# A change to a kernel

A Trainium2 kernel in Tile for eight cores. Each change is traced through the code before it is run; then its result is given, and at the end why.

## The inputs

From the reference program:

~~~python
kernel_name = 'mk_conv_preact_d2_conv_nhwc96_ab3936'
~~~

The reference program's inputs, by name, type and shape, before any split over the cores:

~~~text
x: bfloat16 [16, 64, 64, 96]
L0_conv_W1: bfloat16 [384, 96]
L0_conv_b1: bfloat16 [384]
L0_conv_W2: bfloat16 [96, 384]
L0_conv_b2: bfloat16 [96]
L0_conv_coef: bfloat16 [384, 3]
L1_conv_W_in: bfloat16 [384, 96]
L1_conv_conv_w: bfloat16 [192, 3]
L1_conv_conv_b: bfloat16 [192]
L1_conv_W_x: bfloat16 [38, 192]
L1_conv_W_dt: bfloat16 [192, 6]
L1_conv_b_dt: bfloat16 [192]
L1_conv_A_log: bfloat16 [192, 16]
L1_conv_D: bfloat16 [192]
L1_conv_W_out: bfloat16 [96, 192]
~~~

## The kernel

This version passes the check below. Parts that the changes do not touch are left out, as marked.

~~~python
import numpy as np
import concourse.bass as bass
import concourse.tile as tile
from concourse import mybir
BF = mybir.dt.bfloat16
F32 = mybir.dt.float32
AF = mybir.ActivationFunctionType
OP = mybir.AluOpType
H = W = 64
C = 96
L = H * W
HID = 384
NH, NW = 97, 98
NWH = NW // 2
DI, NS, DTR = 192, 16, 6
KP = 512
NCH = L // (2 * KP)
WCOL = L // 2 + 4
def input_shard_spec():
    return {"x": (("core_a", "core_b", "hbm"), None, None, None)}
def _up(n):
    k = np.arange(-32, 33)
    a = 2 * np.pi * (np.arange(n)[:, None] / n - np.arange(64)[None, :] / 64)
    return np.cos(a[:, :, None] * k).sum(-1) / 64
def _down(n):
    k = np.arange(-32, 33)
    r = np.where(np.abs(k) == 32, 0.5, 1.0)
    a = 2 * np.pi * (np.arange(64)[:, None] / 64 - np.arange(n)[None, :] / n)
    return (np.cos(a[:, :, None] * k) * r).sum(-1) / n
def _tables():
    cols, parts = {}, []
    def put(name, a):
        t = np.zeros((128, a.shape[1]), np.float32)
        t[: a.shape[0]] = a
        cols[name] = (sum(p.shape[1] for p in parts), a.shape[1])
        parts.append(t)
# ... lines 37 to 49 left out
def kernel(tc, ins, outs):
    nc = tc.nc
    V, S, G, PE, SP = nc.vector, nc.scalar, nc.gpsimd, nc.tensor, nc.sync
# ... lines 53 to 57 left out
    with ExitStack() as es:
        const = es.enter_context(tc.sbuf_pool(name="const", bufs=1))
        big = es.enter_context(tc.sbuf_pool(name="big", bufs=1))
        wk = es.enter_context(tc.sbuf_pool(name="wk", bufs=2))
        ps = es.enter_context(tc.psum_pool(name="ps", bufs=1))
        dram = es.enter_context(tc.tile_pool(name="dram", bufs=1, space=bass.MemoryType.DRAM))
        nbuf = {"A": 2, "B": 2, "Y": 2, "M": 2}
        def bank(tag, name="bk"):
            return ps.tile([128, 512], F32, name=name + tag, tag=tag, bufs=nbuf[tag])
        class Cyc:
            def __init__(self, tags):
                self.tags, self.i = tags, 0
            def __call__(self):
                self.i += 1
                return bank(self.tags[self.i % len(self.tags)])
        xws = {}
        def load_x(b):
            t = big.tile([64, 64, C], BF, name="xw%d" % b, tag="Y")
            for q in range(4):
                SP.dma_start(out=t[:, q * 16 : (q + 1) * 16, :], in_=ins["x"][b, q * 16 : (q + 1) * 16].rearrange("h w c -> w h c"))
            xws[b] = t
        load_x(0)
        tb = const.tile([128, tab.shape[1]], BF, name="tb")
        G.dma_start(out=tb[:], in_=tabd[:, :])
        gmt = const.tile([C, C], F32, name="gmt")
        SP.dma_start(out=gmt[:], in_=gmd[:, :])
        def T(name):
            o, n = cols[name]
            return tb[:, o : o + n]
        ident = T("ident")
        raw = big.tile([128, 2, WCOL], BF, name="raw", tag="dl1_1")
        rawf = raw[:].rearrange("p a b -> p (a b)")
        used = [0]
        def ld(parts, dims, src, eng=None, p0=0):
            n = int(np.prod(dims))
            v = rawf[p0 : p0 + parts, used[0] : used[0] + n]
            used[0] += n
            if len(dims) > 1:
                v = v.rearrange("p (a b) -> p a b", b=dims[-1])
            (eng or SP).dma_start(out=v, in_=src)
            return v
        def tmp(parts, dims):
            n = int(np.prod(dims))
            v = rawf[0:parts, used[0] : used[0] + n]
            used[0] += n
            return v.rearrange("p (a b) -> p a b", b=dims[-1]) if len(dims) > 1 else v
# ... lines 104 to 107 left out
        b1r = const.tile([C + 1, HID], BF, name="b1r")
        S.dma_start(out=b1r[C : C + 1, :], in_=ins["L0_conv_b1"][None, :])
# ... lines 110 to 115 left out
        def ldvec(name, src, n):
            t = const.tile([128, 2, n], BF, name=name + "b")
            SP.dma_start(out=t[:, 0, :], in_=src[0:128])
            SP.dma_start(out=t[0:64, 1, :], in_=src[128:192])
            SP.dma_start(out=t[64:128, 1, :], in_=src[128:192])
            f = const.tile([128, 2, n], F32, name=name)
            V.tensor_copy(f[:], t[:])
            return f
        convb = ldvec("convb", ins["L1_conv_conv_b"][:, None], 1)
        bdt = ldvec("bdt", ins["L1_conv_b_dt"][:, None], 1)
        Dv = ldvec("Dv", ins["L1_conv_D"][:, None], 1)
        Al = ldvec("Al", ins["L1_conv_A_log"], NS)
        cyc = Cyc(["M", "A", "M", "A", "A", "B"])
        def tr(out, in_, n_in, scale=None):
            t = cyc()
            f = in_.shape[-1]
            PE.matmul(t[0:f, 0:n_in], in_, ident[0:n_in, 0:n_in], start=True, stop=True)
            V.tensor_copy(out, t[0:f, 0:n_in])
        coff = const.tile([128, 3, 3], F32, name="coff")
        V.tensor_copy(coff[:], coef[:])
        b1f = const.tile([128, 3], F32, name="b1f")
        V.tensor_copy(b1f[:], b1c[:])
        b2f = const.tile([C, 1], F32, name="b2f")
        V.tensor_copy(b2f[:], b2c[:])
        w1T = const.tile([C, HID], BF, name="w1T")
        w2T = tmp(128, [3, C])
        w2c1 = tmp(128, [3, C])
        w2c2 = const.tile([128, 3, C], BF, name="w2c2")
        for t in range(3):
            tr(w1T[:, t * 128 : (t + 1) * 128], W1[:, t, :], 128)
            tr(w2T[:, t, :], W2[:, t * 128 : (t + 1) * 128], C)
            V.tensor_scalar(w2c1[:, t, :], w2T[:, t, :], coff[:, t, 1:2], None, OP.mult)
            V.tensor_scalar(w2c2[:, t, :], w2T[:, t, :], coff[:, t, 2:3], None, OP.mult)
        v0 = const.tile([128, 3], BF, name="v0")
        v0f = const.tile([128, 3], F32, name="v0f")
        V.tensor_tensor(v0f[:], coff[:, :, 1], b1f[:], OP.mult)
        V.tensor_tensor(v0[:], v0f[:], coff[:, :, 0], OP.add)
        pm = cyc()
        for t in range(3):
            PE.matmul(pm[0:C, 0:C], W1[:, t, :], w2c1[:, t, :], start=(t == 0), stop=(t == 2))
        Mt = const.tile([C, C], BF, name="Mt")
# ... lines 157 to 160 left out
        cst0 = const.tile([C, 1], F32, name="cst0")
        V.tensor_tensor(cst0[:], pm[0:C, 0:1], b2f[:], OP.add)
        mhalf = const.tile([C, 1], F32, name="mhalf")
        V.memset(mhalf[:], -0.5)
        def group_norm(st, b, tag):
            mv = wk.tile([C, 2], F32, name="mv")
            V.bn_aggr(mv[:], st[:])
            m2 = wk.tile([C, 2], F32, name="m2")
            V.tensor_copy(m2[:, 0:1], mv[:, 0:1])
            V.scalar_tensor_tensor(m2[:, 1:2], mv[:, 0:1], mv[:, 0:1], mv[:, 1:2], OP.mult, OP.add)
            yield
            pg = bank("M")
            PE.matmul(pg[0:C, 0:2], gmt[:], m2[:], start=True, stop=True)
            g = wk.tile([C, 2], F32, name="gg")
            S.copy(g[:], pg[0:C, 0:2])
            yield
            va = wk.tile([C, 2], F32, name="va")
            V.tensor_tensor(va[:, 0:1], g[:, 0:1], g[:, 0:1], OP.mult)
            V.tensor_tensor(va[:, 1:2], g[:, 1:2], va[:, 0:1], OP.subtract)
            ad = big.tile([C, 2], F32, name="ad%s%d" % (tag, b))
            V.tensor_scalar(va[:, 0:1], va[:, 1:2], 1e-5, None, OP.add)
            yield
            G.tensor_tensor(ad[:, 0:1], va[:, 0:1], mhalf[:], OP.pow)
            yield
            V.scalar_tensor_tensor(ad[:, 1:2], g[:, 0:1], -1.0, ad[:, 0:1], OP.mult, OP.mult)
            return ad
        x1s, xns = {}, {}
        def evac(i, out, in_):
            if i % 2 == 0:
                S.copy(out, in_)
            else:
                V.tensor_copy(out, in_)
        zts = []
        for i in range(2):
            z = big.tile([C + 1, 5 * NH], BF, name="zt%d" % i)
            G.memset(z[C : C + 1, :], 1.0)
            zts.append(z)
        def stage0(b, bk, both_ev):
            ev = (lambda i, o, n: evac(i, o, n)) if both_ev else (lambda i, o, n: S.copy(o, n))
            xT = big.tile([C, L], BF, name="xT", tag="xT")
            xwT = big.tile([64, C, H], BF, name="xwT%d" % b, tag="xP")
            st = wk.tile([C, 8, 6], F32, name="st")
            for q in range(8):
                if b not in xws:
                    load_x(b)
                xw = xws[b]
# ... lines 207 to 209 left out
                for h in range(8):
                    PE.matmul(t[0:C, h * 64 : (h + 1) * 64], xw[:, q * 8 + h, :], ident[0:64, 0:64], start=True, stop=True)
                ev(q, xT[:, q * 512 : (q + 1) * 512], t[0:C, :])
                yield
                V.bn_stats(st[:, q, :], xT[:, q * 512 : (q + 1) * 512])
            Y = big.tile([128, NWH, C], BF, name="Y", tag="Y")
            uw = T("uw")
            for c0 in range(0, C, 10):
                n = min(10, C - c0)
                t = bk()
                for c in range(c0, c0 + n):
# ... lines 221 to 223 left out
                yield
            ad = yield from group_norm(st, b, "g")
            w1s = big.tile([C + 1, HID], BF, name="w1s%d" % b)
            V.tensor_scalar(w1s[0:C, :], w1T[:], ad[:, 0:1], None, OP.mult)
            db = wk.tile([C, 1], BF, name="db")
            V.tensor_copy(db[:], ad[:, 1:2])
# ... lines 230 to 233 left out
            Ms = big.tile([C, C], BF, name="Ms%d" % b)
            V.tensor_scalar(Ms[:], Mt[:], ad[:, 0:1], None, OP.mult)
            t = bk()
            PE.matmul(t[0:C, 0:1], Mt[:], db[:], start=True, stop=True)
            cst = big.tile([C, 1], F32, name="cst%d" % b)
            V.tensor_tensor(cst[:], t[0:C, 0:1], cst0[:], OP.add)
            yield
            P = big.tile([NH, C, NW], BF, name="P", tag="xP")
# ... lines 242 to 244 left out
            def up(j):
                hf, i0 = jobs[j]
                n = min(5, NWH - i0)
                t = bk()
                for i in range(n):
                    PE.matmul(t[0:C, i * NH : (i + 1) * NH], Y[:, i0 + i, :], uh[hf], start=True, stop=True)
                Z = zts[j % 2]
                ev(1, Z[0:C, 0 : n * NH], t[0:C, 0 : n * NH])
            def one(j):
                n = min(5, NWH - jobs[j][1])
                sqs[j] = sq = wk.tile([128, 3, 5 * NH], BF, name="sq")
                for ht in range(3):
                    t = bk()
                    PE.matmul(t[:, 0 : n * NH], w1s[:, ht * 128 : (ht + 1) * 128], zts[j % 2][:, 0 : n * NH], start=True, stop=True)
                    S.activation(sq[:, ht, 0 : n * NH], t[:, 0 : n * NH], AF.Square)
                    yield
            def two(j):
                hf, i0 = jobs[j]
                n = min(5, NWH - i0)
                sq = sqs.pop(j)
                t = bk()
                for i in range(n):
                    for ht in range(3):
                        PE.matmul(t[0:NH, i * C : (i + 1) * C], sq[:, ht, i * NH : (i + 1) * NH], w2c2[:, ht, :], start=(ht == 0), stop=(ht == 2))
                w0 = hf * NWH + i0
                ev(1, P[:, :, w0 : w0 + n], t[0:NH, 0 : n * C].rearrange("p (w c) -> p c w", c=C))
# ... lines 271 to 279 left out
            R = big.tile([NW, H, C], BF, name="R", tag="Y")
# ... lines 281 to 287 left out
            x1 = big.tile([C, L + 8], BF, name="x1_%d" % b)
            st = wk.tile([C, 8, 6], F32, name="st")
# ... lines 290 to 302 left out
            xn = big.tile([C, L + 2], BF, name="xn", tag="xT")
# ... lines 304 to 316 left out
        cwf = const.tile([96, 2, 3], F32, name="cwf")
        V.tensor_copy(cwf[:], cw[:])
        WcT = const.tile([C, 3, 320], BF, name="WcT")
        WzT = const.tile([C, 320], BF, name="WzT")
        for w in (WcT[:, :, 128:192], WcT[:, :, 256:320], WzT[:, 128:192], WzT[:, 256:320]):
            G.memset(w, 0.0)
        def w2(w, ph):
            return w[:, 192 - 64 * ph : 320 - 64 * ph]
        def trw(w, t, in_):
            if t == 0:
                tr(w[:, 0:96], in_, 96)
            else:
                x_ = cyc()
                PE.matmul(x_[0:96, 0:96], in_, ident[0:96, 0:96], start=True, stop=True)
                V.tensor_copy(w[:, 96:128], x_[0:96, 0:32])
                V.tensor_copy(w[:, 192:256], x_[0:96, 32:96])
        for t in range(2):
            for k in range(3):
                wsc = wk.tile([96, C], BF, name="wsc")
# ... lines 336 to 341 left out
        def both(out, lhs_of, rhs):
            n = rhs.shape[-1]
            t = cyc()
            PE.matmul(t[:, 0:n], lhs_of(0, 128), rhs, start=True, stop=True)
            V.tensor_copy(out[:, 0, :], t[:, 0:n])
            t = cyc()
            PE.matmul(t[0:64, 0:n], lhs_of(128, 192), rhs, start=True, stop=True)
            PE.matmul(t[64:128, 0:n], lhs_of(128, 192), rhs, start=True, stop=True)
            V.tensor_copy(out[:, 1, :], t[:, 0:n])
        Wd = const.tile([128, 2, 320], BF, name="Wd")
# ... lines 352 to 354 left out
        def phases(src, n, name):
            t = const.tile([128, 2, n], BF, name=name)
            V.memset(t[:], 0.0)
            for ph in range(2):
                r = slice(64 * ph, 64 * ph + 64)
                V.tensor_copy(t[r, ph, :], src[r, 1, :])
            return t
        WdP = phases(Wd, 320, "WdP")
        WxT = const.tile([128, 2, 38], BF, name="WxT")
        both(WxT, lambda a, b: Wx[:, a:b], ident[0:38, 0:38])
        WoT = const.tile([128, 2, C], BF, name="WoT")
        both(WoT, lambda a, b: Wout[:, a:b], ident[0:C, 0:C])
        WoP = phases(WoT, C, "WoP")
        WB = const.tile([128, 2, 128], BF, name="WB")
        WC = const.tile([128, 2, 128], BF, name="WC")
# ... lines 370 to 372 left out
        WBP, WCP = phases(WB, 128, "WBP"), phases(WC, 128, "WCP")
        Ae = const.tile([128, 2, NS], F32, name="Ae")
        S.activation(Ae[:], Al[:], AF.Exp)
        Aneg = const.tile([128, 2, NS], BF, name="Aneg")
        V.tensor_scalar(Aneg[:], Ae[:], -1.0, None, OP.mult)
        selA = const.tile([128, 128, NS], BF, name="selA")
        V.tensor_tensor(selA[:], ident[:, :, None].to_broadcast([128, 128, NS]), Aneg[:, 0, None, :].to_broadcast([128, 128, NS]), OP.mult)
        two_i = wk.tile([128, 64], BF, name="two_i", bufs=1)
        V.tensor_tensor(two_i[:], ident[:, 0:64], ident[:, 64:128], OP.add)
        selP = const.tile([128, 64, NS], BF, name="selP")
        V.tensor_tensor(selP[:], two_i[:, :, None].to_broadcast([128, 64, NS]), Aneg[:, 1, None, :].to_broadcast([128, 64, NS]), OP.mult)
        Ag = const.tile([128, 24], BF, name="Ag")
        SP.dma_start(out=Ag[:], in_=ins["L1_conv_A_log"].rearrange("(g d) n -> (d n) g", d=8))
        Agf = const.tile([128, 24], F32, name="Agf")
        S.activation(Agf[:], Ag[:], AF.Exp)
        Acol = const.tile([128, 24], F32, name="Acol")
        V.tensor_scalar(Acol[:], Agf[:], -1.0, None, OP.mult)
        dD = const.tile([128, 2, 128], BF, name="dD")
        for h in range(2):
            V.tensor_scalar(dD[:, h, :], ident, Dv[:, h, 0:1], None, OP.mult)
        for _ in s0:
            pass
        mam = {}
        chain = [None]
        manual = [False]
        ublast = [None]
        def prelude(b, bk, bk3):
            xn = xns[b]
            a1 = {n: big.tile([128, 2, WCOL], BF, name=n + "1_%d" % b) for n in ("xc", "dl")}
            a2 = {n: big.tile([128, WCOL], BF, name=n + "2_%d" % b) for n in ("xc", "dl")}
            mam[b] = (a1, a2)
            for n in ("xc", "dl"):
                V.memset(a1[n][:, :, 0:2], 0.0)
                V.memset(a2[n][:, 0:2], 0.0)
            def off(ph, c):
                return (c * KP + 1) if ph == 0 else (c * KP + 2)
            def mv(ph, c, k):
                s = 2 * c * KP + ph + k
                return xn[:, s : s + 2 * KP - 1 : 2]
            def grouped(acts, mm):
                if manual[0]:
                    for f in acts:
                        f()
                    return
                after = mm
                with tc.high_priority():
                    for f in acts:
                        a_ = f()
                        if after is mm:
                            tc.add_manual_dep(a_.ins, mm.ins.name, mybir.DependencyInfo(mybir.DependencyClass.Sync, mybir.DependencyReason.DATA), reason="one table load")
                            after = chain[0]
                        if after is not None:
                            tc.add_manual_dep(a_.ins, after.ins.name, mybir.DependencyInfo(mybir.DependencyClass.NoSync, mybir.DependencyReason.DATA), reason="one table load")
                        after = a_
                chain[0] = after
            def act(dst, src, fn, bias):
                return lambda: S.activation(dst, src, fn, **({"bias": bias} if bias is not None else {}))
            def acts_of(n, fn, c, t, t2, bias):
                r = []
                for ph in range(2):
                    o = off(ph, c)
                    r.append(act(a1[n][:, ph, o : o + KP], t[ph][:, :], fn, bias[:, 0, :] if bias is not None else None))
                for ph in range(2):
                    o = off(ph, c)
                    q = slice(64 * ph, 64 * ph + 64)
                    r.append(act(a2[n][q, o : o + KP], t2[q, :], fn, bias[q, 1, :] if bias is not None else None))
                return r
            def silu(n, wts, bias, c):
                k_ = len(wts)
                t = []
                for ph in range(2):
                    t.append(bk())
                    for i, (w, k) in enumerate(wts):
                        PE.matmul(t[ph][:, :], w[:, 0:128], mv(ph, c, k), start=(i == 0), stop=(i == k_ - 1))
                    yield "hold"
                t2 = bk3()
                for i, (w, k) in enumerate(wts):
                    for ph in range(2):
                        mm = PE.matmul(t2[:, :], w2(w, ph), mv(ph, c, k), start=(i == 0 and ph == 0), stop=(i == k_ - 1 and ph == 1))
                grouped(acts_of(n, AF.Silu, c, t, t2, bias), mm)
                yield "cool"
            def wrap(n):
                V.tensor_copy(a1[n][:, 0, L // 2 + 1 : L // 2 + 2], a1[n][:, 0, 1:2])
                V.tensor_copy(a2[n][0:64, L // 2 + 1 : L // 2 + 2], a2[n][0:64, 1:2])
            def xc(c):
                yield from silu("xc", [(WcT[:, k, :], k) for k in range(3)], convb, c)
                if c == 0:
                    wrap("xc")
            def z(c):
                yield from silu("z", [(WzT[:, :], 2)], None, c)
                if c == 0:
                    wrap("z")
            def dl(c):
                t = []
                for ph in range(2):
                    t.append(bk())
                    o = off(ph, c)
                    PE.matmul(t[ph][:, :], Wd[:, 0, 0:128], a1["xc"][:, ph, o : o + KP], start=True, stop=False)
                    PE.matmul(t[ph][:, :], WdP[:, ph, 0:128], a2["xc"][:, c * KP + 1 + ph : c * KP + 1 + ph + KP], start=False, stop=True)
                    yield "hold"
                t2 = bk3()
                for ph in range(2):
                    o = off(ph, c)
                    PE.matmul(t2[:, :], w2(Wd[:, 0, :], ph), a1["xc"][:, ph, o : o + KP], start=(ph == 0), stop=False)
                    mm = PE.matmul(t2[:, :], w2(WdP[:, ph, :], ph), a2["xc"][:, c * KP + 1 + ph : c * KP + 1 + ph + KP], start=False, stop=(ph == 1))
                grouped(acts_of("dl", AF.Softplus, c, t, t2, bdt), mm)
                yield "cool"
                if c == 0:
                    wrap("dl")
            return {"xc": xc, "dl": dl, "z": z}
        dir2s = [big.tile([128, KP], BF, name="dir2_%d" % i) for i in range(2)]
        for t in dir2s:
            G.memset(t[64:128, :], 0.0)
        hcs = {b: big.tile([128, 24], F32, name="hc%d" % b) for b in range(2)}
        preps = {}
        usl, uul = slice(2, KP + 2), slice(1, KP + 1)
        def spans(c):
            k0 = c * KP
            return k0, slice(k0 + 2, k0 + 2 + KP), slice(k0 + 1, k0 + 1 + KP)
        def prep(b, c):
            a1, a2 = mam[b]
            k0, sh, un = spans(c)
            def bc(Wt, WtP, ph, sl):
                t = bank("M")
                PE.matmul(t[:, :], Wt[:, 0, :], a1["xc"][:, ph, sl], start=True, stop=False)
                PE.matmul(t[:, :], WtP[:, ph, :], a2["xc"][:, sl], start=False, stop=True)
                return t
            u1 = wk.tile([128, 2, KP + 2], BF, name="u1")
            u2 = wk.tile([128, KP + 2], BF, name="u2")
            sl = slice(k0, k0 + KP + 2)
            V.tensor_tensor(u1[:, 0, :], a1["dl"][:, 0, sl], a1["xc"][:, 0, sl], OP.mult)
            V.tensor_tensor(u1[:, 1, 1 : KP + 1], a1["dl"][:, 1, sh], a1["xc"][:, 1, sh], OP.mult)
            yield
            Bt = wk.tile([128, 2, KP], BF, name="Bt")
            Ct = wk.tile([128, 2, KP], BF, name="Ct")
            S.copy(Bt[:, 0, :], bc(WB, WBP, 0, un)[:, :])
            yield
            S.copy(Bt[:, 1, :], bc(WB, WBP, 1, sh)[:, :])
            V.tensor_tensor(u2[:], a2["dl"][:, sl], a2["xc"][:, sl], OP.mult)
            yield
            S.copy(Ct[:, 0, :], bc(WC, WCP, 0, sh)[:, :])
            yield
            S.copy(Ct[:, 1, :], bc(WC, WCP, 1, sh)[:, :])
            dp1 = wk.tile([128, KP], BF, name="dp1")
            V.tensor_tensor(dp1[:], a1["dl"][:, 0, un], a1["dl"][:, 1, sh], OP.add)
            yield
            cb = wk.tile([128, KP], BF, name="cb", bufs=1)
            V.tensor_tensor(cb[:], Ct[:, 0, :], bc(WB, WBP, 0, sh)[:, :], OP.mult)
            if c == NCH - 1:
                V.memset(Ct[:, 0, KP - 1 : KP], 0.0)
            dp2 = wk.tile([128, KP], BF, name="dp2")
            S.copy(dp2[0:64, :], a2["dl"][0:64, un])
            S.copy(dp2[64:128, :], a2["dl"][64:128, sh])
            yield
            pS = bank("M")
            PE.matmul(pS[:, :], T("eighth"), cb[:], start=True, stop=True)
            dir1 = wk.tile([128, KP], BF, name="dir1", bufs=1)
            dir2 = dir2s[c % 2]
            V.tensor_tensor(dir1[:], u1[:, 0, usl], pS[:, :], OP.mult)
            V.tensor_tensor(dir2[0:64, :], u2[0:64, usl], pS[0:64, :], OP.mult)
            preps[b, c] = (u1, u2, dp1, dp2, Bt, Ct, dir1, dir2)
            yield
        groups = [(b, c, g) for b in range(2) for c in range(NCH) for g in range(24)]
        NG = len(groups)
        gs = {}
        ygs = {}
        def at(i):
            b, c, gg = groups[i]
            a1, a2 = mam[b]
            k0, sh, un = spans(c)
            u1, u2, dp1, dp2, Bt, Ct, dir1, dir2 = preps[b, c]
            o = {"b": b, "c": c, "gg": gg, "Bt": Bt, "Ct": Ct}
            if gg < 16:
                r = slice(8 * gg, 8 * gg + 8)
                o["lS"] = selA[:, r].rearrange("p d n -> p (d n)")
                o["mS"] = dp1
                o["u"] = [(u1[r, :, 1 : KP + 1], 2)]
                o["d"] = [(a1["dl"][r, :, sh], 2)]
            else:
                g = gg - 16
                r, r2 = slice(8 * g, 8 * g + 8), slice(64 + 8 * g, 72 + 8 * g)
                o["lS"], o["mS"] = selP[:, r].rearrange("p d n -> p (d n)"), dp2
                o["u"] = [(u2[r, uul], 1), (u2[r2, usl], 1)]
                o["d"] = [(a2["dl"][r, sh], 1), (a2["dl"][r2, sh], 1)]
            return o
        def bcast(t, parts):
            for k, (src, n) in enumerate(parts):
                if n == 2:
                    for ph in range(2):
                        d = SP.dma_start(out=t[:, ph, :], in_=src[:, None, ph, :].to_broadcast([8, 16, KP]))
                else:
                    d = SP.dma_start(out=t[:, k, :], in_=src[:, None, :].to_broadcast([8, 16, KP]))
            return d
        def f_loadd(i):
            o = gs[i] = at(i)
            o["db"] = wk.tile([128, 2, KP], BF, name="dbc", bufs=3)
            bcast(o["db"], o["d"])
        def f_loadu(i):
            o = gs[i]
            o["ub"] = wk.tile([128, 2, KP], BF, name="ub", bufs=3)
            ublast[0] = bcast(o["ub"], o["u"])
        def f_exp(i):
            o = gs[i]
            t = o["tS"] = bank("A")
            PE.matmul(t[:, :], o["lS"], o["mS"][:], start=True, stop=True)
            ab = wk.tile([128, 2, KP], BF, name="ab", bufs=3)
            S.activation(ab[:], o["db"][:], AF.Exp, scale=Acol[:, o["gg"] : o["gg"] + 1])
            o["aE"], o["aO"] = ab[:, 0, :], ab[:, 1, :]
        def f_expS(i):
            o = gs[i]
            o["aS"] = wk.tile([128, KP], F32, name="aS")
            S.activation(o["aS"][:], o.pop("tS")[:, :], AF.Exp)
        def f_bb(i):
            o = gs[i]
            o["bb"] = wk.tile([128, 2, KP], BF, name="bb")
            V.tensor_tensor(o["bb"][:], o["ub"][:], o["Bt"][:], OP.mult)
        def f_m(i):
            o = gs[i]
            o["m"] = wk.tile([128, KP], BF, name="m", bufs=1)
            V.tensor_tensor(o["m"][:], o["aO"], o["bb"][:, 0, :], OP.mult)
        def f_pB(i):
            o = gs[i]
            o["pB"] = bank("B")
            PE.matmul(o["pB"][:, :], ident, o["bb"][:, 1, :], start=True, stop=False)
            PE.matmul(o["pB"][:, :], ident, o["m"][:], start=False, stop=True)
        def f_scan(i):
            o = gs[i]
            o["hh"] = wk.tile([128, KP], BF, name="hh")
            hc = hcs[o["b"]]
            gg = o["gg"]
            V.tensor_tensor_scan(o["hh"][:], o["aS"][:], o["pB"][:, :], 0.0 if o["c"] == 0 else hc[:, gg : gg + 1], OP.mult, OP.add)
        def f_q1(i):
            o = gs[i]
            gg = o["gg"]
            if o["c"] < NCH - 1:
                G.tensor_copy(hcs[o["b"]][:, gg : gg + 1], o["hh"][:, KP - 1 : KP])
            o["q1"] = wk.tile([128, KP], BF, name="q1")
            G.tensor_tensor(o["q1"][:], o["Ct"][:, 1, :], o["hh"][:], OP.mult)
        def f_ca(i):
            o = gs[i]
            o["ca"] = wk.tile([128, KP], BF, name="ca")
            G.tensor_tensor(o["ca"][:], o["Ct"][:, 0, :], o["aE"], OP.mult)
        def f_q0(i):
            o = gs[i]
            o["q0"] = wk.tile([128, KP], BF, name="q0")
            V.tensor_tensor(o["q0"][:], o["ca"][:], o["hh"][:], OP.mult)
        pYs = {}
        def f_y(i):
            o = gs.pop(i)
            b, c, gg = groups[i]
            a1, a2 = mam[b]
            k0, sh, un = spans(c)
            dir1, dir2 = preps[b, c][6:8]
            if gg == 0:
                pY = pYs[b, c, 0] = [bank("Y"), bank("Y")]
                PE.matmul(pY[0][:, :], dD[:, 0, :], a1["xc"][:, 0, sh], start=True, stop=False, skip_group_check=True)
                PE.matmul(pY[0][:, :], ident, dir1[:], start=False, stop=False, skip_group_check=True)
                PE.matmul(pY[1][:, :], dD[:, 0, :], a1["xc"][:, 1, sh], start=True, stop=False, skip_group_check=True)
            elif gg == 16:
                pY = pYs[b, c, 1] = [bank("Y")]
                PE.matmul(pY[0][:, :], dD[:, 1, :], a2["xc"][:, sh], start=True, stop=False, skip_group_check=True)
                PE.matmul(pY[0][:, :], ident, dir2[:], start=False, stop=False, skip_group_check=True)
            if gg < 16:
                yE, yO = pYs[b, c, 0]
                iE = iO = gg
            else:
                yE = yO = pYs[b, c, 1][0]
                iE, iO = gg - 16, gg - 8
            last = gg in (15, 23)
            PE.matmul(yE[:, :], s8[:, 120 - 8 * iE : 248 - 8 * iE], o["q0"][:], start=False, stop=last and gg == 15, skip_group_check=True)
            PE.matmul(yO[:, :], s8[:, 120 - 8 * iO : 248 - 8 * iO], o["q1"][:], start=False, stop=last, skip_group_check=True)
        def gate(b, c, part):
            a1, a2 = mam[b]
            k0, sh, un = spans(c)
            pY = pYs.pop((b, c, part))
            if part == 0:
                yg1 = wk.tile([128, 2, KP], BF, name="yg1", bufs=1)
                for ph in range(2):
                    V.tensor_tensor(yg1[:, ph, :], pY[ph][:, :], a1["z"][:, ph, sh], OP.mult)
                ygs[b, c] = [yg1]
            else:
                yg2 = wk.tile([128, KP], BF, name="yg2", bufs=1)
                V.tensor_tensor(yg2[:], pY[0][:, :], a2["z"][:, sh], OP.mult)
                ygs[b, c].append(yg2)
        def proj(b, c):
            x1 = x1s[b]
            k0, sh, un = spans(c)
            yg1, yg2 = ygs.pop((b, c))
            ob = wk.tile([128, 8, C], BF, name="ob", bufs=1)
            obv = ob[:].rearrange("p (q two) c -> p q two c", two=2)
            for ph in (1, 0):
                t = bank("M")
                for q in range(4):
                    o = t[:, q * C : (q + 1) * C]
                    x0 = 2 * k0 + 2 + 2 * q - ph
                    PE.matmul(o, yg1[:, ph, q::4], WoT[:, 0, :], start=True, stop=False)
                    PE.matmul(o, yg2[:, q::4], WoP[:, ph, :], start=False, stop=False)
                    PE.matmul(o, x1[:, x0 : x0 + 1017 : 8], ident[0:C, 0:C], start=False, stop=True)
                S.copy(obv[:, :, 1 - ph, :], t[:, 0 : 4 * C].rearrange("p (q c) -> p q c", c=C))
                yield
            gather(b, c, ob)
            yield
        out_flat = outs[0].rearrange("(r two) h w c -> r two (h w c)", two=2)
        stores = []
        def gather(b, c, ob):
# ... lines 678 to 680 left out
            if final:
                every = big.tile([128, 8, n], BF, name="every", tag="xP")
                pat = "R p f -> S p R f"
                slot = lambda r: every[:, r, :]
            else:
                every = dram.tile([8, 128, n], BF, name="every%d_%d" % (b, c))
# ... lines 687 to 692 left out
            def store(r):
                if c < NCH - 1:
                    d = SP.dma_start(out=out_flat[r, b, t0 * C : (t0 + 2 * KP) * C].rearrange("(p f) -> p f", p=128), in_=slot(r))
                else:
                    d = SP.dma_start(out=out_flat[r, b, t0 * C : t0 * C + 127 * n].rearrange("(p f) -> p f", p=127), in_=slot(r)[0:127])
                    SP.dma_start(out=out_flat[r : r + 1, b, t0 * C + 127 * n : L * C], in_=slot(r)[127:128, 0 : 7 * C])
                    SP.dma_start(out=out_flat[r : r + 1, b, 0:C], in_=slot(r)[127:128, 7 * C : n])
                tc.add_manual_dep(d.ins, ublast[0].ins.name, mybir.DependencyInfo(mybir.DependencyClass.NoSync, mybir.DependencyReason.DATA), reason="spread the stores")
            def last():
                SP.dma_start(out=out_flat[:, b, t0 * C : t0 * C + 127 * n].rearrange("r (p f) -> p r f", p=127), in_=every[0:127])
                S.dma_start(out=out_flat[:, b, t0 * C + 127 * n : L * C][None], in_=every[127:128, :, 0 : 7 * C])
                S.dma_start(out=out_flat[:, b, 0:C][None], in_=every[127:128, :, 7 * C : n])
            if final:
                last()
            else:
                stores.append([5])
                for r in range(8):
                    stores.extend([(store, r), [1]])
        def step_store():
            if stores:
                if isinstance(stores[0], list):
                    stores[0][0] -= 1
                    if stores[0][0] == 0:
                        stores.pop(0)
                else:
                    f, r = stores.pop(0)
                    f(r)
        tags3 = lambda: bank("A")
        def run(gen):
            for _ in gen:
                pass
        def zalloc(b):
            a1, a2 = mam[b]
            a1["z"] = big.tile([128, 2, WCOL], BF, name="z1_%d" % b, tag="z1")
            a2["z"] = big.tile([128, WCOL], BF, name="z2_%d" % b, tag="z2")
        mk = prelude(0, wide, wide)
        for n in ("xc", "dl"):
            for c in range(NCH):
                run(mk[n](c))
        zalloc(0)
        for c in range(NCH):
            run(mk["z"](c))
        run(prep(0, 0))
        mk1 = {}
        def first():
            yield from stage0(1, narrow, False)
            mk1.update(prelude(1, narrow, tags3))
            for n, c in (("xc", 0), ("xc", 1), ("xc", 2), ("dl", 0), ("dl", 1)):
                yield from mk1[n](c)
            yield from prep(1, 0)
        def second():
            yield from mk1["xc"](3)
            yield from mk1["dl"](2)
            yield from prep(1, 1)
            zalloc(1)
            yield from mk1["z"](0)
            yield from mk1["z"](1)
            yield from mk1["dl"](3)
        urgent = []
        for c in range(1, NCH):
            urgent.append((24 * c - 16, lambda c=c: prep(0, c)))
        urgent.append((NG // 2 + 30, lambda: mk1["z"](2)))
        urgent.append((NG // 2 + 34, lambda: prep(1, 2)))
        urgent.append((NG // 2 + 50, lambda: mk1["z"](3)))
        urgent.append((NG // 2 + 58, lambda: prep(1, 3)))
        NP = 8 + 10 + 7 + 20 * 5 + 12 + 8 + 7 + 15 + 7
        bg = [first(), NP, 0]
        active = []
        held = [None]
        cool = [0]
        def one_step(gen):
            try:
                r = next(gen)
                held[0] = gen if r == "hold" else None
                if r == "cool":
                    cool[0] = 2
                return True
            except StopIteration:
                held[0] = None
                return False
        def fillers(i):
            budget = 1
            if i == NG // 2:
                assert bg[0] is None, "the second batch is late"
                bg[:] = [second(), 32, 0]
            for s_, g in [u for u in urgent if u[0] <= i]:
                urgent.remove((s_, g))
                active.append(g())
            if i < NG // 2:
                want = bg[1] * (i + 1) / 80
            else:
                want = 2 * (i - NG // 2)
            if cool[0] > 1:
                cool[0] -= 1
                return
            if active and (held[0] is None or held[0] is active[0]):
                if not one_step(active[0]):
                    active.pop(0)
            if cool[0]:
                cool[0] -= 1
                return
            while bg[0] is not None and bg[2] < want and not cool[0] and (held[0] is None or held[0] is bg[0]):
                bg[2] += 1
                if not one_step(bg[0]):
                    bg[0] = None
        ET = mybir.EngineType
        manual[0] = True
        ok = lambda i: 0 <= i < NG
        with tc.manual_schedule(engines={ET.PE, ET.Activation, ET.DVE, ET.Pool}):
            for i in range(-5, NG + 3):
                if ok(i + 5):
                    f_loadd(i + 5)
                if ok(i + 4):
                    f_loadu(i + 4)
                if ok(i + 3):
                    f_exp(i + 3)
                if ok(i):
                    f_scan(i)
                if ok(i + 2):
                    f_expS(i + 2)
                p = i - 2
                if ok(p) and groups[p][2] in (15, 23):
                    b, c, gg = groups[p]
                    gate(b, c, 0 if gg == 15 else 1)
                    if gg == 23:
                        active.insert(0 if held[0] is None else 1, proj(b, c))
                if ok(i):
                    f_q1(i)
                if ok(i + 1):
                    f_m(i + 1)
                    f_ca(i + 1)
                if i >= 0:
                    fillers(i)
                if ok(i + 1):
                    f_pB(i + 1)
                if ok(i - 1):
                    f_y(i - 1)
                if ok(i + 2):
                    f_bb(i + 2)
                if ok(i):
                    f_q0(i)
                step_store()
            while active:
                if not one_step(active[0]):
                    active.pop(0)
        while stores:
            step_store()
~~~

## The check

Each version is built for the chip and then run in the instruction-level simulator with its race detector on. The run must end, and the outputs must be finite and agree with the reference within bounds. A version can fail by a data race, a semaphore race, a deadlock, NaN or inf, wrong values, a read of memory that it has not written, or a refusal by the build. The simulator fills memory that was never written with NaN and refuses most reads of bytes that still belong to an earlier tile. Tile gives a tile its slot at its first write; tiles of one tag take their slots in the order in which the code first writes them, while other ready work may be reordered; a deadlock over slots is found when the kernel is built.

## Change 1, to the kernel above

~~~diff
--- before.py
+++ after.py
@@ -168,20 +168,20 @@
             m2 = wk.tile([C, 2], F32, name="m2")
             V.tensor_copy(m2[:, 0:1], mv[:, 0:1])
             V.scalar_tensor_tensor(m2[:, 1:2], mv[:, 0:1], mv[:, 0:1], mv[:, 1:2], OP.mult, OP.add)
-            yield
+            yield 0.1
             pg = bank("M")
             PE.matmul(pg[0:C, 0:2], gmt[:], m2[:], start=True, stop=True)
             g = wk.tile([C, 2], F32, name="gg")
             S.copy(g[:], pg[0:C, 0:2])
-            yield
+            yield 0.1
             va = wk.tile([C, 2], F32, name="va")
             V.tensor_tensor(va[:, 0:1], g[:, 0:1], g[:, 0:1], OP.mult)
             V.tensor_tensor(va[:, 1:2], g[:, 1:2], va[:, 0:1], OP.subtract)
             ad = big.tile([C, 2], F32, name="ad%s%d" % (tag, b))
             V.tensor_scalar(va[:, 0:1], va[:, 1:2], 1e-5, None, OP.add)
-            yield
+            yield 0.1
             G.tensor_tensor(ad[:, 0:1], va[:, 0:1], mhalf[:], OP.pow)
-            yield
+            yield 0.1
             V.scalar_tensor_tensor(ad[:, 1:2], g[:, 0:1], -1.0, ad[:, 0:1], OP.mult, OP.mult)
             return ad
         x1s, xns = {}, {}
@@ -210,7 +210,7 @@
                 for h in range(8):
                     PE.matmul(t[0:C, h * 64 : (h + 1) * 64], xw[:, q * 8 + h, :], ident[0:64, 0:64], start=True, stop=True)
                 ev(q, xT[:, q * 512 : (q + 1) * 512], t[0:C, :])
-                yield
+                yield 0.48 if q % 2 else 1.85
                 V.bn_stats(st[:, q, :], xT[:, q * 512 : (q + 1) * 512])
             Y = big.tile([128, NWH, C], BF, name="Y", tag="Y")
             uw = T("uw")
@@ -387,9 +387,12 @@
         S.activation(Agf[:], Ag[:], AF.Exp)
         Acol = const.tile([128, 24], F32, name="Acol")
         V.tensor_scalar(Acol[:], Agf[:], -1.0, None, OP.mult)
-        dD = const.tile([128, 2, 128], BF, name="dD")
-        for h in range(2):
-            V.tensor_scalar(dD[:, h, :], ident, Dv[:, h, 0:1], None, OP.mult)
+        dD = const.tile([128, 3, 128], BF, name="dD")
+        V.memset(dD[:, 1:3], 0.0)
+        V.tensor_scalar(dD[:, 0, :], ident, Dv[:, 0, 0:1], None, OP.mult)
+        for ph in range(2):
+            r = slice(64 * ph, 64 * ph + 64)
+            V.tensor_scalar(dD[r, 1 + ph, :], ident[r, :], Dv[r, 1, 0:1], None, OP.mult)
         for _ in s0:
             pass
         mam = {}
@@ -432,10 +435,13 @@
                 for ph in range(2):
                     o = off(ph, c)
                     r.append(act(a1[n][:, ph, o : o + KP], t[ph][:, :], fn, bias[:, 0, :] if bias is not None else None))
+                if n != "z":
+                    r.append(act(a2[n][:, c * KP + 1 : (c + 1) * KP + 1], t2[:, :], fn, bias[:, 1, :]))
+                    return r
                 for ph in range(2):
                     o = off(ph, c)
                     q = slice(64 * ph, 64 * ph + 64)
-                    r.append(act(a2[n][q, o : o + KP], t2[q, :], fn, bias[q, 1, :] if bias is not None else None))
+                    r.append(act(a2[n][q, o : o + KP], t2[q, :], fn, None))
                 return r
             def silu(n, wts, bias, c):
                 k_ = len(wts)
@@ -453,7 +459,8 @@
                 yield "cool"
             def wrap(n):
                 V.tensor_copy(a1[n][:, 0, L // 2 + 1 : L // 2 + 2], a1[n][:, 0, 1:2])
-                V.tensor_copy(a2[n][0:64, L // 2 + 1 : L // 2 + 2], a2[n][0:64, 1:2])
+                rows = slice(0, 64 if n == "z" else 128)
+                V.tensor_copy(a2[n][rows, L // 2 + 1 : L // 2 + 2], a2[n][rows, 1:2])
             def xc(c):
                 yield from silu("xc", [(WcT[:, k, :], k) for k in range(3)], convb, c)
                 if c == 0:
@@ -468,13 +475,13 @@
                     t.append(bk())
                     o = off(ph, c)
                     PE.matmul(t[ph][:, :], Wd[:, 0, 0:128], a1["xc"][:, ph, o : o + KP], start=True, stop=False)
-                    PE.matmul(t[ph][:, :], WdP[:, ph, 0:128], a2["xc"][:, c * KP + 1 + ph : c * KP + 1 + ph + KP], start=False, stop=True)
+                    PE.matmul(t[ph][:, :], WdP[:, ph, 0:128], a2["xc"][:, c * KP + 1 : c * KP + 1 + KP], start=False, stop=True)
                     yield "hold"
                 t2 = bk3()
                 for ph in range(2):
                     o = off(ph, c)
                     PE.matmul(t2[:, :], w2(Wd[:, 0, :], ph), a1["xc"][:, ph, o : o + KP], start=(ph == 0), stop=False)
-                    mm = PE.matmul(t2[:, :], w2(WdP[:, ph, :], ph), a2["xc"][:, c * KP + 1 + ph : c * KP + 1 + ph + KP], start=False, stop=(ph == 1))
+                    mm = PE.matmul(t2[:, :], w2(WdP[:, ph, :], ph), a2["xc"][:, c * KP + 1 : c * KP + 1 + KP], start=False, stop=(ph == 1))
                 grouped(acts_of("dl", AF.Softplus, c, t, t2, bdt), mm)
                 yield "cool"
                 if c == 0:
@@ -495,7 +502,7 @@
             def bc(Wt, WtP, ph, sl):
                 t = bank("M")
                 PE.matmul(t[:, :], Wt[:, 0, :], a1["xc"][:, ph, sl], start=True, stop=False)
-                PE.matmul(t[:, :], WtP[:, ph, :], a2["xc"][:, sl], start=False, stop=True)
+                PE.matmul(t[:, :], WtP[:, ph, :], a2["xc"][:, un if ph == 1 else sl], start=False, stop=True)
                 return t
             u1 = wk.tile([128, 2, KP + 2], BF, name="u1")
             u2 = wk.tile([128, KP + 2], BF, name="u2")
@@ -520,9 +527,6 @@
             V.tensor_tensor(cb[:], Ct[:, 0, :], bc(WB, WBP, 0, sh)[:, :], OP.mult)
             if c == NCH - 1:
                 V.memset(Ct[:, 0, KP - 1 : KP], 0.0)
-            dp2 = wk.tile([128, KP], BF, name="dp2")
-            S.copy(dp2[0:64, :], a2["dl"][0:64, un])
-            S.copy(dp2[64:128, :], a2["dl"][64:128, sh])
             yield
             pS = bank("M")
             PE.matmul(pS[:, :], T("eighth"), cb[:], start=True, stop=True)
@@ -530,7 +534,7 @@
             dir2 = dir2s[c % 2]
             V.tensor_tensor(dir1[:], u1[:, 0, usl], pS[:, :], OP.mult)
             V.tensor_tensor(dir2[0:64, :], u2[0:64, usl], pS[0:64, :], OP.mult)
-            preps[b, c] = (u1, u2, dp1, dp2, Bt, Ct, dir1, dir2)
+            preps[b, c] = (u1, u2, dp1, Bt, Ct, dir1, dir2)
             yield
         groups = [(b, c, g) for b in range(2) for c in range(NCH) for g in range(24)]
         NG = len(groups)
@@ -540,20 +544,20 @@
             b, c, gg = groups[i]
             a1, a2 = mam[b]
             k0, sh, un = spans(c)
-            u1, u2, dp1, dp2, Bt, Ct, dir1, dir2 = preps[b, c]
+            u1, u2, dp1, Bt, Ct, dir1, dir2 = preps[b, c]
             o = {"b": b, "c": c, "gg": gg, "Bt": Bt, "Ct": Ct}
             if gg < 16:
                 r = slice(8 * gg, 8 * gg + 8)
                 o["lS"] = selA[:, r].rearrange("p d n -> p (d n)")
-                o["mS"] = dp1
+                o["mS"] = dp1[:]
                 o["u"] = [(u1[r, :, 1 : KP + 1], 2)]
                 o["d"] = [(a1["dl"][r, :, sh], 2)]
             else:
                 g = gg - 16
                 r, r2 = slice(8 * g, 8 * g + 8), slice(64 + 8 * g, 72 + 8 * g)
-                o["lS"], o["mS"] = selP[:, r].rearrange("p d n -> p (d n)"), dp2
-                o["u"] = [(u2[r, uul], 1), (u2[r2, usl], 1)]
-                o["d"] = [(a2["dl"][r, sh], 1), (a2["dl"][r2, sh], 1)]
+                o["lS"], o["mS"] = selP[:, r].rearrange("p d n -> p (d n)"), a2["dl"][:, un]
+                o["u"] = [(u2[r, uul], 1), (u2[r2, uul], 1)]
+                o["d"] = [(a2["dl"][r, sh], 1), (a2["dl"][r2, un], 1)]
             return o
         def bcast(t, parts):
             for k, (src, n) in enumerate(parts):
@@ -573,11 +577,13 @@
             ublast[0] = bcast(o["ub"], o["u"])
         def f_exp(i):
             o = gs[i]
-            t = o["tS"] = bank("A")
-            PE.matmul(t[:, :], o["lS"], o["mS"][:], start=True, stop=True)
             ab = wk.tile([128, 2, KP], BF, name="ab", bufs=3)
             S.activation(ab[:], o["db"][:], AF.Exp, scale=Acol[:, o["gg"] : o["gg"] + 1])
             o["aE"], o["aO"] = ab[:, 0, :], ab[:, 1, :]
+        def f_tS(i):
+            o = gs[i]
+            t = o["tS"] = bank("A")
+            PE.matmul(t[:, :], o["lS"], o["mS"], start=True, stop=True)
         def f_expS(i):
             o = gs[i]
             o["aS"] = wk.tile([128, KP], F32, name="aS")
@@ -622,7 +628,7 @@
             b, c, gg = groups[i]
             a1, a2 = mam[b]
             k0, sh, un = spans(c)
-            dir1, dir2 = preps[b, c][6:8]
+            dir1, dir2 = preps[b, c][5:7]
             if gg == 0:
                 pY = pYs[b, c, 0] = [bank("Y"), bank("Y")]
                 PE.matmul(pY[0][:, :], dD[:, 0, :], a1["xc"][:, 0, sh], start=True, stop=False, skip_group_check=True)
@@ -631,6 +637,7 @@
             elif gg == 16:
                 pY = pYs[b, c, 1] = [bank("Y")]
                 PE.matmul(pY[0][:, :], dD[:, 1, :], a2["xc"][:, sh], start=True, stop=False, skip_group_check=True)
+                PE.matmul(pY[0][:, :], dD[:, 2, :], a2["xc"][:, un], start=False, stop=False, skip_group_check=True)
                 PE.matmul(pY[0][:, :], ident, dir2[:], start=False, stop=False, skip_group_check=True)
             if gg < 16:
                 yE, yO = pYs[b, c, 0]
@@ -740,61 +747,63 @@
             for n, c in (("xc", 0), ("xc", 1), ("xc", 2), ("dl", 0), ("dl", 1)):
                 yield from mk1[n](c)
             yield from prep(1, 0)
-        def second():
             yield from mk1["xc"](3)
             yield from mk1["dl"](2)
-            yield from prep(1, 1)
+        def second():
             zalloc(1)
             yield from mk1["z"](0)
             yield from mk1["z"](1)
+            yield from prep(1, 1)
             yield from mk1["dl"](3)
         urgent = []
         for c in range(1, NCH):
-            urgent.append((24 * c - 16, lambda c=c: prep(0, c)))
-        urgent.append((NG // 2 + 30, lambda: mk1["z"](2)))
-        urgent.append((NG // 2 + 34, lambda: prep(1, 2)))
-        urgent.append((NG // 2 + 50, lambda: mk1["z"](3)))
-        urgent.append((NG // 2 + 58, lambda: prep(1, 3)))
-        NP = 8 + 10 + 7 + 20 * 5 + 12 + 8 + 7 + 15 + 7
-        bg = [first(), NP, 0]
+            urgent.append((24 * c - 21, lambda c=c: prep(0, c)))
+        H2 = NG // 2
+        urgent.append((H2 + 24, lambda: mk1["z"](2)))
+        urgent.append((H2 + 30, lambda: prep(1, 2)))
+        urgent.append((H2 + 46, lambda: mk1["z"](3)))
+        urgent.append((H2 + 54, lambda: prep(1, 3)))
+        bg = [first()]
         active = []
         held = [None]
-        cool = [0]
+        credit = [0.0]
         def one_step(gen):
             try:
                 r = next(gen)
-                held[0] = gen if r == "hold" else None
-                if r == "cool":
-                    cool[0] = 2
-                return True
             except StopIteration:
                 held[0] = None
                 return False
+            held[0] = gen if r == "hold" else None
+            credit[0] -= r if isinstance(r, float) else {"hold": 0.05, "cool": 4.2, None: 0.46}[r]
+            return True
         def fillers(i):
-            budget = 1
-            if i == NG // 2:
-                assert bg[0] is None, "the second batch is late"
-                bg[:] = [second(), 32, 0]
+            if i == H2:
+                bg.append(second())
+            if bg[0] is None and len(bg) > 1:
+                bg.pop(0)
             for s_, g in [u for u in urgent if u[0] <= i]:
                 urgent.remove((s_, g))
                 active.append(g())
-            if i < NG // 2:
-                want = bg[1] * (i + 1) / 80
-            else:
-                want = 2 * (i - NG // 2)
-            if cool[0] > 1:
-                cool[0] -= 1
-                return
-            if active and (held[0] is None or held[0] is active[0]):
-                if not one_step(active[0]):
-                    active.pop(0)
-            if cool[0]:
-                cool[0] -= 1
-                return
-            while bg[0] is not None and bg[2] < want and not cool[0] and (held[0] is None or held[0] is bg[0]):
-                bg[2] += 1
-                if not one_step(bg[0]):
-                    bg[0] = None
+            credit[0] = min(credit[0] + (RATE if i < H2 else (1.25 if i < H2 + 20 else 0.9)), 2.0)
+            first_ = True
+            while credit[0] > 0 and (active or bg[0] is not None):
+                if held[0] is not None:
+                    gen = held[0]
+                elif active:
+                    gen = active[0]
+                else:
+                    gen = bg[0]
+                    if gen is None:
+                        break
+                first_ = False
+                if not one_step(gen):
+                    if gen is bg[0]:
+                        bg[0] = None
+                    else:
+                        active.remove(gen)
+                elif held[0] is not None:
+                    break
+        RATE = 1.35
         ET = mybir.EngineType
         manual[0] = True
         ok = lambda i: 0 <= i < NG
@@ -808,14 +817,12 @@
                     f_exp(i + 3)
                 if ok(i):
                     f_scan(i)
-                if ok(i + 2):
-                    f_expS(i + 2)
                 p = i - 2
                 if ok(p) and groups[p][2] in (15, 23):
                     b, c, gg = groups[p]
                     gate(b, c, 0 if gg == 15 else 1)
                     if gg == 23:
-                        active.insert(0 if held[0] is None else 1, proj(b, c))
+                        active.insert(0, proj(b, c))
                 if ok(i):
                     f_q1(i)
                 if ok(i + 1):
@@ -823,10 +830,14 @@
                     f_ca(i + 1)
                 if i >= 0:
                     fillers(i)
+                if ok(i + 2):
+                    f_expS(i + 2)
                 if ok(i + 1):
                     f_pB(i + 1)
                 if ok(i - 1):
                     f_y(i - 1)
+                if ok(i + 3):
+                    f_tS(i + 3)
                 if ok(i + 2):
                     f_bb(i + 2)
                 if ok(i):
~~~

### Trace

1. Hunks in order.
 - `group_norm` and the `stage0` bank loop yield floats instead of None.
 - `dD` grows from 2 to 3 blocks, with rows 0:64 of block 1 and rows 64:128 of block 2 nonzero.
 - `acts_of` writes xc/dl `a2` in one 128-row activation at `c*KP+1`. z keeps its two half writes.
 - `wrap` covers 128 rows for xc/dl.
 - `dl` and `bc` read `a2["xc"]` at other columns.
 - `dp2` is removed, and `preps` becomes a 7-tuple.
 - `mS`, `u` and `d` in `at` are re-sliced.
 - `f_tS` is split from `f_exp` (tag A).
 - `f_y` gains one matmul.
 - `first`/`second` are re-cut, `urgent` times move, `fillers` runs on credit, and `f_expS`/`f_tS` move.

2. New `a2` layout. Rows 64:128 (phase 1) move from columns k0+2.. to k0+1... Which readers must shift?
 - `dl` with `WdP[:, ph]` reads k0+1..k0+KP for both phases, and `phases` zeroes the other half.
 - `bc` with ph 1 uses `un`.
 - `d` uses `a2["dl"][r2, un]`, and `u` uses `u2[r2, uul]` (local 1 = k0+1).
 - `mS` is `a2["dl"][:, un]`: lower `un`, upper the old `sh`. That is exactly what `dp2` held.
 - `dir2` uses only the lower half.
 
 Every printed reader of xc/dl is moved. `gate` reads z at `sh`, and z keeps `off(ph, c)`.

3. Does a zero weight meet unwritten bytes (0·NaN)? `bc` with ph 0 and `sh` reads upper rows to k0+KP+1. In the last chunk that is 1536+513 = 2049. The upper half is no longer written there by chunk 3, which ends at 2048. `rows = slice(0, 64 if n == "z" else 128)` makes `wrap` write column 2049 on all rows, so this closes. Column 0 comes from `V.memset(a2[n][:, 0:2], 0.0)`. In earlier chunks, column k0+513 is the first column of chunk c+1, taken up in step 8.

4. Operands.
 - The bias `bias[:, 1, :]` is filled on both halves by `ldvec`'s two loads of `src[128:192]`.
 - `dD[r, 1 + ph]`, `ident[r, :]` and `Dv[r, 1, 0:1]` all start at partition 0 or 64, so they agree.
 - In `f_y`, block 1 takes lower rows at `sh` and block 2 upper rows at `un`, both accumulating before `dir2`. Only the first has `start=True`.
 - `o["mS"]` is already an AP, and `f_tS` drops the `[:]`.
 - `preps[b, c][5:7]` is dir1, dir2 in the 7-tuple.
 - SBUF: `dD` adds 256 B, and dropping `dp2` frees 2 × 1024 B.

5. Tag A, two banks. At `fillers(i)` the live bank is tS(i+2), made at the end of trip i-1. tS(i+1) was read by `f_expS` in trip i-1. So `t2 = bk3()` takes that slot and its activations are in the same step. Then `f_expS(i+2)` reads, and `f_tS(i+3)` takes a slot already read. A second silu finish in one call is impossible: credit is at most 2.0 and a cool costs 4.2. First trips: tS(0) at i=-3, expS(0) at i=-2, scan(0) at i=0. The order is backward-only.

6. Held banks. `narrow` is defined on a left-out line. Between holds, `gen = held[0]` runs alone and `elif held[0] is not None: break` ends the call, so prep and proj cannot ask for a bank meanwhile. A silu thus spans three calls. `active.insert(0, proj)` cannot overtake it.

7. Deadlines of the credit scheduler; H2 = 96. Yield counts inside stage0's left-out lines are taken from the removed `NP` sum.
 - stage0: 4·(1.85+0.48) = 9.32; 10·0.46 = 4.6; two groups of 4·0.1+3·0.46 = 3.56; 120·0.46 = 55.2. Total 72.7.
 - Five silus 21.5; six prep steps 2.76; active prep(0,1..3) 9.66 and proj(0,0..2) 4.14. Sum 110.8.
 - The cap of 2.0 loses at most about 1.95 per silu, so 9.8, giving 120.5.
 
 `f_loadd(96)` at i=91 needs `preps[1,0]`, with 91·1.35 = 122.9 granted through i=90. It is met, narrowly in the worst case and typically near i=86.

8. Then xc(3) and dl(2) add 8.6 plus losses, so `first` ends between about 93 and 99. The old assertion is gone, and a late `first` only delays `second` through `bg.pop(0)`. From there z(0), z(1), prep(1,1) and proj(0,3) cost about 13, plus up to 3.7 lost, at 1.25 per call. prep(1,1) ends near H2+12, at worst about H2+16, and is needed before `f_loadd(120)` at H2+19. z(1) is done by about H2+14 at worst, before `gate(1,0,0)` at H2+17. dl(3) follows before H2+20, well ahead of prep(1,2) at H2+30, which reads dl column 1537.

9. Does z(0) of batch 1 want slot z1 or z2 too early? The last reader of the old z is `gate(0,3,1)`, p=95, at i=97, which reads `a2["z"]`, tag z2; `a1["z"]`, tag z1, is last read earlier, by `gate(0,3,0)`. `second` is appended at i=96 at the earliest, and its first step is a hold that breaks the call. The second hold falls at 97 and the activations at 98 or later. The reader precedes the write in manual order, so there is no slot cycle.

10. Other slots.
 - `dir1` (one buffer): chunk c is read at i=24c+1, and prep(0,c+1) starts at 24c+3. In batch 1, (1,0) is read at 97; (1,1) at H2+25 before prep(1,2) at H2+30; (1,2) at H2+49 before prep(1,3) at H2+54.
 - `u1`/`Bt`/`Ct` (two buffers): prep(0,2) at 27 reuses chunk 0's, last read at 23. prep(1,2) reuses (1,0)'s, last read at H2+23. prep(1,1) follows i=95.
 - `yg1`/`yg2`: proj enters at 24c+25 and the next gate comes at 24c+41. Proj's three steps at the head of `active` fit.

11. Late z: z(2) starts at H2+24 and is done about H2+26, against `gate(1,1,0)` at H2+41. z(3) starts at H2+46, against H2+65. prep(1,2) and prep(1,3) beat H2+43 and H2+67. At the end, `while active` drains whatever proj is left.

12. Forecast: no fault stands. The riskiest access is the upper half of `a2` at column 2049, closed by the 128-row `wrap`. Next is the z2 slot, closed by the hold break. The remaining doubt is the narrow margin at i=91 with stage0's yields partly unseen.

Verdict before the run: it passes the check (chance of passing: 77 in 100).

### Result

The version passed the check.

## Why change 1 passed

A near version deadlocked:

~~~text
concourse.bass_interp.DeadlockException: Deadlock detected!
Tile bkA_5319 (needed by I-5320, InstMatmult from kernel.py::457) is waiting for a slot of tag 'A' of pool 'ps' (bufs=2); all of that tag's slots are held by bkA_5272, bkA_5306.
Tile dbc_5378 (needed by I-5379, InstDMACopy from kernel.py::568) is waiting for a slot of tag 'dbc' (without tag= or offset=, a tile's tag is its name) of pool 'wk' (bufs=3); all of that tag's slots are held by dbc_5266, dbc_5300, dbc_5341.
[cut]
~~~

From that version to this one:

~~~diff
--- before.py
+++ after.py
@@ -578,9 +578,11 @@
         def f_exp(i):
             o = gs[i]
-            t = o["tS"] = bank("A")
-            PE.matmul(t[:, :], o["lS"], o["mS"], start=True, stop=True)
             ab = wk.tile([128, 2, KP], BF, name="ab", bufs=3)
             S.activation(ab[:], o["db"][:], AF.Exp, scale=Acol[:, o["gg"] : o["gg"] + 1])
             o["aE"], o["aO"] = ab[:, 0, :], ab[:, 1, :]
+        def f_tS(i):
+            o = gs[i]
+            t = o["tS"] = bank("A")
+            PE.matmul(t[:, :], o["lS"], o["mS"], start=True, stop=True)
         def f_expS(i):
             o = gs[i]
@@ -835,4 +837,6 @@
                 if ok(i - 1):
                     f_y(i - 1)
+                if ok(i + 3):
+                    f_tS(i + 3)
                 if ok(i + 2):
                     f_bb(i + 2)
~~~

The easiest place to break is PSUM tag `A`, which has two banks and, beside the `tS` matmuls, a second customer that the kernel had before the change too: `t2 = bk3()` with `tags3 = lambda: bank("A")`. In the same trip `f_expS(i + 2)` now comes after `fillers(i)`.

In the near version `f_exp(i + 3)` took its bank before the fillers, while the bank of i+2 was still unread, since its reader `f_expS(i + 2)` followed the fillers. Both slots were then held. A silu or dl step inside `fillers` asked for a third, and the release it needed sat behind it in the manual order of the engines. The message matches: a `bkA` tile needed by an `InstMatmult` waits while two `bkA` tiles hold all slots. The `dbc` line is likely a consequence: `ab` reads of `db` queue behind the stalled work.

Here `f_tS` allocates after `f_expS(i + 2)`, under `if ok(i + 3): f_tS(i + 3)`. At `fillers(i)` only the bank of i+2 is unread, so `t2` gets the other slot, and its `grouped` activations are issued in the same step. The rule comes from the code's order and the message: a slot's last reader must not sit, in the manual order of its engine, behind the write that reuses the slot or behind work that waits for that write.

On a chip. No chip run of this version is shown, and a pass in the simulator leaves that open.

The trace in hindsight. The forecast was right; step 5 decided it, finding the one live `A` bank at `fillers(i)` and the reader placed before `f_tS`. The near run confirms that this order matters.

Step 4's byte counts are right: per partition `dD` adds 256 B and dropping `dp2` frees 2 × 1024 B. Step 7's 9.32, 72.7 and 110.8 recount correctly from its own terms.



Step 7 rests on left-out `stage0` lines and on the removed `NP` sum; step 6 rests on the unseen `narrow`. The pass settles that `preps[1, 0]` exists in time and that no slot cycle remains, but not the margin of either.

To carry over. When a fixed-order kernel lets filler work borrow a PSUM tag, count the tag's unread banks at the filler call and check that each slot's last reader is issued before the write that reuses it.
